# A change to a kernel

A Trainium2 kernel in raw Bass. Each change is traced through the code before it is run; then its result is given, and at the end why.

## The inputs

From the reference program:

~~~python
kernel_name = 'mk_flamingo_gated_d1_seqx_r4_c8a348'
~~~

The reference program's inputs, by name, type and shape:

~~~text
x: float32 [4, 512, 256]
ctx_1024: float32 [4, 512, 256]
g_xattn: float32 [1]
g_ffn: float32 [1]
L0_xattn_wq: float32 [1024, 256]
L0_xattn_wk: float32 [1024, 256]
L0_xattn_wv: float32 [1024, 256]
L0_xattn_wo: float32 [256, 1024]
L0_ffn_shared_up: float32 [2, 128, 256]
L0_ffn_shared_down: float32 [2, 256, 128]
L0_ffn_routed_up: float32 [16, 128, 256]
L0_ffn_routed_down: float32 [16, 256, 128]
L0_ffn_router_w: float32 [16, 256]
~~~

## The kernel

This version passes the check below.

~~~python
from contextlib import ExitStack
import numpy as np
from concourse import mybir
F32 = mybir.dt.float32
F32R = mybir.dt.float32r
ALU = mybir.AluOpType
ACT = mybir.ActivationFunctionType
AX_X = mybir.AxisListType.X
P = 128
B, L, D = 4, 512, 256
H, DH, W = 16, 64, 64
HALF = DH // 2
ROPE_BASE = 10000.0
KC = D // P
TT = L // P
G = 4
GD = G * DH
GROUPS = H // G
UNITS = B * GROUPS
CHUNKS = UNITS * G
NS, NR, TOPK = 2, 16, 4
NE = NS + NR
SENT = 8 - TOPK
EPS = 1e-5
SCALE = float(DH) ** -0.5
MASKED = -1e30
PIECE = KC * D
WPIECES = 4 * GROUPS
RAW = 4
def products(stationary, moving):
    (sh, sl), (mh, ml) = stationary, moving
    return ((sh, mh), (sh, ml), (sl, mh))
def build(nc, x_d, ctx_d, gx_d, gf_d, w_d, e_d, rw_d, cos_d, sin_d, mask_d, ident_d, out_d):
    with ExitStack() as ctx:
        def sb(name, shape, dt=F32):
            return ctx.enter_context(nc.sbuf_tensor(name, shape, dt))
        def sem(name):
            return ctx.enter_context(nc.semaphore(name))
        x = sb("x", [P, B, TT, D])
        wh = sb("wh", [P, NE, PIECE], F32R)
        wl = sb("wl", [P, NE, PIECE], F32R)
        raw = sb("raw", [P, RAW, PIECE])
        xTh = [sb(f"xTh{i}", [P, KC, L], F32R) for i in range(2)]
        xTl = [sb(f"xTl{i}", [P, KC, L], F32R) for i in range(2)]
        craw = sb("craw", [P, KC, L])
        cos = sb("cos", [P, L])
        sin = sb("sin", [P, 2, L])
        mask = sb("mask", [P, 2, P])
        ident = sb("ident", [P, P])
        xn = sb("xn", [P, TT, D])
        stats = sb("stats", [P, TT, 6])
        mv = sb("mv", [P, TT, 2])
        vare = sb("vare", [P, TT])
        rstd = sb("rstd", [P, TT])
        mhalf = sb("mhalf", [P, TT])
        gates_in = sb("gates_in", [P, 2])
        tg = sb("tg", [P, 2])
        rw = sb("rw", [P, KC, NR])
        rwh = sb("rwh", [P, KC, NR], F32R)
        rwl = sb("rwl", [P, KC, NR], F32R)
        sizes = dict(rot1=(2, 2, L), rot2=(2, 2, L), qT=(2, 2, L), kT=(2, 2, W + L),
                     v_al=(2, TT, GD), v_sh=(2, TT, GD))
        arena = sb("arena", [P, sum(int(np.prod(s)) for s in sizes.values())])
        cuts, at = {}, 0
        for name, (a, b, c) in sizes.items():
            cuts[name] = arena[:, at:at + a * b * c].rearrange("p (a b c) -> p a b c", a=a, b=b)
            at += a * b * c
        rot1, rot2 = cuts["rot1"], cuts["rot2"]
        qT, kT = cuts["qT"], cuts["kT"]
        v_al, v_sh = cuts["v_al"], cuts["v_sh"]
        gate_bc = arena[:, 0:NR * L].rearrange("p (e n) -> p e n", e=NR)
        sneg = sb("sneg", [P, 2, TT, P])
        prob = sb("prob", [P, 3, TT, P])
        pT = sb("pT", [P, 4, TT, P])
        nmax = sb("nmax", [P, 4, TT])
        rsum = sb("rsum", [P, 4, TT])
        rinv = sb("rinv", [P, 2, TT])
        oTh = sb("oTh", [P, 2, L], F32R)
        oTl = sb("oTl", [P, 2, L], F32R)
        act_g = sneg[:, :, :, :].rearrange("p a t c -> p a (t c)")
        act_f = prob[:, :, :, :].rearrange("p a t c -> p a (t c)")
        lmax = sb("lmax", [P, TT])
        lex = sb("lex", [P, TT, NR])
        lexp = sb("lexp", [P, TT, NR])
        lsum = sb("lsum", [P, TT])
        linv = sb("linv", [P, TT])
        pr = sb("pr", [P, TT, NR + SENT])
        top = sb("top", [P, TT, 8])
        rep = sb("rep", [P, TT, NR + SENT])
        gate = sb("gate", [P, TT, NR])
        gT = craw[0:NR, 0, :]
        gT_d = nc.dram_tensor("gate_scratch", (B, NR, L), F32).ap()
        ring = [ctx.enter_context(nc.psum_tensor(f"ring{i}", [P, 2, L], F32)) for i in range(2)]
        psS = [ctx.enter_context(nc.psum_tensor(f"psS{i}", [P, TT, P], F32)) for i in range(2)]
        psT = ctx.enter_context(nc.psum_tensor("psT", [P, TT, P], F32))
        psO = ctx.enter_context(nc.psum_tensor("psO", [P, L], F32))
        in_x = [sem(f"in_x{b}") for b in range(B)]
        in_ctx = sem("in_ctx")
        in_raw = [sem(f"in_raw{i}") for i in range(RAW)]
        in_ident, in_rope = sem("in_ident"), sem("in_rope")
        in_const = sem("in_const")
        pool_init = sem("pool_init")
        w_hi = sem("w_hi")
        w_lo_v = sem("w_lo_v")
        w_lo_p = sem("w_lo_p")
        rw_hi, rw_lo = sem("rw_hi"), sem("rw_lo")
        c_hi, c_lo = sem("c_hi"), sem("c_lo")
        tg_done = sem("tg_done")
        ln_stat = sem("ln_stat")
        ln_rstd = sem("ln_rstd")
        ln_norm = sem("ln_norm")
        xT_pe, xT_hi, xT_lo = sem("xT_pe"), sem("xT_hi"), sem("xT_lo")
        qk_pe = [sem("q_pe"), sem("k_pe")]
        qk_mul = [sem("q_mul"), sem("k_mul")]
        qk_add = [sem("q_add"), sem("k_add")]
        q_in = [sem(f"q_in{i}") for i in range(2)]
        k_in = [sem(f"k_in{i}") for i in range(2)]
        v_pe, v_out = sem("v_pe"), sem("v_out")
        v_in = [sem(f"v_in{i}") for i in range(2)]
        s_pe, s_max, s_exp = sem("s_pe"), sem("s_max"), sem("s_exp")
        s_inv, s_norm = sem("s_inv"), sem("s_norm")
        p_pe, p_out = sem("p_pe"), sem("p_out")
        oT_pe, oT_hi, oT_lo = sem("oT_pe"), sem("oT_hi"), sem("oT_lo")
        y_pe, y_out = sem("y_pe"), sem("y_out")
        dve_link, pool_link = sem("dve_link"), sem("pool_link")
        r_pe, r_sub, r_exp, r_gate = sem("r_pe"), sem("r_sub"), sem("r_exp"), sem("r_gate")
        gT_pe, gT_out, gT_dram = sem("gT_pe"), sem("gT_out"), sem("gT_dram")
        gate_in = [sem(f"gate_in{i}") for i in range(NR)]
        up_pe, f_gelu, f_mul = sem("up_pe"), sem("f_gelu"), sem("f_mul")
        f_hi, f_lo, down_pe = sem("f_hi"), sem("f_lo"), sem("down_pe")
        z_out, out_done = sem("z_out"), sem("out_done")
        def slot(i):
            return i if i < NE else i - NE
        def expert_piece(e):
            return WPIECES + e
        prologue = [("ctx", 0), ("w", 0), ("w", 1), ("stat", 0), ("norm", 0), ("k", 0), ("w", 2),
                    ("xT", 0), ("v", 0), ("q", 0), ("w", 3), ("w", 4), ("w", 5), ("k", 1), ("v", 1),
                    ("w", 6), ("w", 7)]
        steps = []
        for c in range(CHUNKS + 4):
            u, k = divmod(c, 4)
            b, g = divmod(u, GROUPS)
            jobs = []
            if k == 0 and u + 1 < UNITS:
                jobs.append(("q", u + 1))
            if k == 1 and 1 <= u and u + 1 < UNITS:
                jobs.append(("k", u + 1))
            if k == 1 and g == 2 and b + 1 < B:
                jobs.append(("xT", b + 1))
            if k == 2 and 1 <= u and u + 1 < UNITS:
                jobs.append(("v", u + 1))
            if k == 3 and u >= 1:
                jobs.append(("y", u - 1))
            if k == 3 and g == 2 and b + 1 < B:
                jobs.append(("ctx", b + 1))
            if u < 2 and k >= 2:
                jobs += [("w", 8 + 4 * u + 2 * (k - 2)), ("w", 9 + 4 * u + 2 * (k - 2))]
            if k == 3 and g == 1 and b + 1 < B:
                jobs.append(("stat", b + 1))
            if k == 0 and g == 2 and b + 1 < B:
                jobs.append(("norm", b + 1))
            jobs += {(UNITS - 3, 1): [("stat", B)], (UNITS - 3, 3): [("norm", B)],
                     (UNITS - 2, 1): [("xT", B)], (UNITS - 2, 2): [("r", 0)],
                     (UNITS - 1, 0): [("gT", 0)]}.get((u, k), [])
            if (u, k) == (UNITS - 4, 0):
                jobs += [("w", expert_piece(e)) for e in range(NS)]
            if k == 0 and u >= UNITS - 2:
                first = NS + 4 * (u - (UNITS - 2))
                jobs += [("w", expert_piece(e)) for e in range(first, first + 4)]
            steps.append((c, jobs))
        attended = {2 * p + 4: p for p in range(CHUNKS // 2)}
        experts = [(b, e) for b in range(B) for e in range(NE)]
        N = len(experts)
        after = {n: [] for n in range(N + 2)}
        after[0] += [("w", expert_piece(e)) for e in range(NE - 4, NE)]
        for b in range(B - 1):
            for e, kind in ((1, "stat"), (2, "norm"), (4, "xT"), (7, "r"), (10, "gT")):
                after[b * NE + e].append((kind, b + 1 + (B if kind in ("stat", "norm", "xT") else 0)))
        for b in range(B):
            after[b * NE + NE + 1].append(("z", b))
        in_ring = ("xT", "q", "k", "v", "y", "r", "gT")
        jobs_a = [j for jobs in [prologue] + [jobs for _, jobs in steps] for j in jobs]
        ring_jobs = [j for j in jobs_a if j[0] in in_ring]
        ring_at = {j: n for n, j in enumerate(ring_jobs)}
        def banks(job):
            if job in ring_at:
                r = ring[ring_at[job] % 2]
                return [r[:, 0, :], r[:, 1, :]]
            return [psT[:, :, :].rearrange("p t c -> p (t c)"),
                    psO[:, :]]
        def both_banks(job):
            return ring[ring_at[job] % 2]
        def released(job):
            kind, n = job
            return {"xT": (xT_lo, n + 1), "q": (qk_mul[0], n + 1), "k": (qk_mul[1], n + 1),
                    "v": (v_out, n + 1), "y": (y_out, n + 1),
                    "r": (r_sub, n + 1), "gT": (gT_out, n + 1)}[kind]
        def fillings(u):
            return u // 2 + 1
        def side(j):
            return 0 if j < B else (j - B) % 2
        def wait_w_lo(eng, i):
            if i < 3:
                eng.wait_ge(w_lo_v, i + 1)
            else:
                eng.wait_ge(w_lo_p, i - 2)
        def wait_slot_free(eng, i):
            if i >= NE:
                g, m = divmod(slot(i), 4)
                eng.wait_ge(y_pe if m == 3 else v_pe, (B - 1) * GROUPS + g + 1)
        consts = 16 * 4
        block = ctx.enter_context(nc.Block())
        @block.sync
        def _(sp):
            def load_piece(i):
                if i >= RAW:
                    sp.wait_ge(w_hi, i - RAW + 1)
                    wait_w_lo(sp, i - RAW)
                src = w_d[i] if i < WPIECES else e_d[i - WPIECES]
                sp.dma_start(raw[:, i % RAW, :], src).then_inc(in_raw[i % RAW], 16)
            def load_ctx(b):
                if b:
                    sp.wait_ge(c_lo, b)
                sp.dma_start(craw[:, :, :], ctx_d[b]).then_inc(in_ctx, 16)
            def lay_heads(u, is_k):
                sp.wait_ge(qk_add[is_k], u + 1)
                if u >= 2:
                    sp.wait_ge(s_pe, G * (u - 1))
                if is_k and u < 2:
                    sp.wait_ge(pool_init, 1)
                for h in range(G):
                    for half in range(2):
                        row = (h % 2) * DH + half * HALF
                        dst = (kT[row:row + HALF, u % 2, h // 2, W:W + L] if is_k
                               else qT[row:row + HALF, u % 2, h // 2, :])
                        sp.dma_start(dst, rot1[h * HALF:(h + 1) * HALF, int(is_k), half, :]
                                     ).then_inc((k_in if is_k else q_in)[u % 2], 16)
            def shift_values(u):
                sp.wait_ge(v_out, u + 1)
                sp.dma_start(v_sh[W:P, u % 2, :, :], v_al[0:W, u % 2, :, :]).then_inc(v_in[u % 2], 16)
                sp.dma_start(v_sh[0:W, u % 2, 1:TT, :],
                             v_al[W:P, u % 2, 0:TT - 1, :]).then_inc(v_in[u % 2], 16)
            def spread_gates(b):
                sp.wait_ge(gT_out, b + 1)
                sp.dma_start(gT_d[b], gT).then_inc(gT_dram, 16)
                sp.wait_ge(gT_dram, 16 * (b + 1))
                for r in range(NR):
                    if b:
                        sp.wait_ge(f_mul, (b - 1) * NR + r + 1)
                    elif r == 0:
                        sp.wait_ge(s_pe, CHUNKS)
                    sp.dma_start(gate_bc[:, r, :],
                                 gT_d[b, r].partition_broadcast(P)).then_inc(gate_in[r], 16)
            load_ctx(0)
            sp.dma_start(x[:, 0, :, :], x_d[0]).then_inc(in_x[0], 16)
            load_piece(0)
            sp.dma_start(ident[:, :], ident_d).then_inc(in_ident, 16)
            load_piece(1)
            load_piece(2)
            sp.dma_start(cos[:, :], cos_d).then_inc(in_rope, 16)
            sp.dma_start(sin[:, :, :], sin_d).then_inc(in_rope, 16)
            load_piece(3)
            for dst, src in ((mask[:, :, :], mask_d), (rw[:, :, :], rw_d),
                             (gates_in[:, 0:1], gx_d.partition_broadcast(P)),
                             (gates_in[:, 1:2], gf_d.partition_broadcast(P))):
                sp.dma_start(dst, src).then_inc(in_const, 16)
            for b in range(1, B):
                sp.dma_start(x[:, b, :, :], x_d[b]).then_inc(in_x[b], 16)
            def store(b):
                sp.wait_ge(z_out, b + 1)
                sp.dma_start(out_d[b], x[:, b, :, :]).then_inc(out_done, 16)
            def do(job):
                kind, n = job
                if kind == "w" and n + RAW < WPIECES + NE:
                    load_piece(n + RAW)
                elif kind == "ctx" and n + 1 < B:
                    load_ctx(n + 1)
                elif kind in "qk":
                    lay_heads(n, kind == "k")
                elif kind == "v":
                    shift_values(n)
                elif kind == "gT":
                    spread_gates(n)
                elif kind == "z":
                    store(n)
            for job in jobs_a + [j for n in range(N + 2) for j in after[n]]:
                do(job)
            sp.wait_ge(out_done, 16 * B)
        @block.gpsimd
        def _(pool):
            links = [0]
            def link(ins):
                links[0] += 1
                ins.then_inc(pool_link, 1)
                pool.wait_ge(pool_link, links[0])
            pool.memset(kT[:, :, :, 0:W], 0.0)
            pool.memset(v_sh[0:W, :, 0, :], 0.0)
            pool.memset(pr[:, :, NR:], -1.0)
            pool.memset(mhalf[:, :], -0.5).then_inc(pool_init, 1)
            pool.wait_ge(pool_init, 1)
            def do(job):
                kind, n = job
                if kind == "w" and n >= 3:
                    pool.wait_ge(w_hi, n + 1)
                    pool.tensor_tensor(wl[:, slot(n), :], raw[:, n % RAW, :],
                                       wh[:, slot(n), :].bitcast(F32),
                                       ALU.subtract).then_inc(w_lo_p, 1)
                elif kind == "ctx" and n:
                    pool.wait_ge(c_hi, n + 1)
                    pool.tensor_tensor(xTl[1][:, :, :], craw[:, :, :], xTh[1][:, :, :].bitcast(F32),
                                       ALU.subtract).then_inc(c_lo, 1)
                elif kind in "qk":
                    i = "qk".index(kind)
                    pool.wait_ge(qk_mul[i], n + 1)
                    pool.tensor_tensor(rot1[:, i, :, :], rot1[:, i, :, :], rot2[:, i, :, :],
                                       ALU.add).then_inc(qk_add[i], 1)
                elif kind == "stat":
                    pool.wait_ge(ln_stat, n + 1)
                    link(pool.tensor_scalar(vare[:, :], mv[:, :, 1], EPS, None, ALU.add))
                    pool.tensor_tensor(rstd[:, :], vare[:, :], mhalf[:, :],
                                       ALU.pow).then_inc(ln_rstd, 1)
            for job in jobs_a + [j for n in range(N + 2) for j in after[n]]:
                do(job)
        @block.scalar
        def _(act):
            def round_bank_pair(dst, job, ready, done):
                act.wait_ge(ready, job[1] + 1)
                two = banks(job)
                if job in ring_at:
                    act.activation(dst[:, :, :], both_banks(job)[:, :, :], ACT.Copy).then_inc(done, 1)
                else:
                    act.activation(dst[:, 0, :], two[0], ACT.Copy)
                    act.activation(dst[:, 1, :], two[1], ACT.Copy).then_inc(done, 1)
            def do(job):
                kind, n = job
                if kind == "w":
                    act.wait_ge(in_raw[n % RAW], 16 * (n // RAW + 1))
                    wait_slot_free(act, n)
                    act.activation(wh[:, slot(n), :], raw[:, n % RAW, :], ACT.Copy).then_inc(w_hi, 1)
                elif kind == "ctx":
                    act.wait_ge(in_ctx, 16 * (n + 1))
                    if n:
                        act.wait_ge(v_pe, GROUPS * n)
                    act.activation(xTh[1][:, :, :], craw[:, :, :], ACT.Copy).then_inc(c_hi, 1)
                elif kind == "xT":
                    round_bank_pair(xTh[side(n)], job, xT_pe, xT_hi)
                elif kind == "v":
                    act.wait_ge(v_pe, n + 1)
                    if n >= 2:
                        act.wait_ge(oT_pe, 2 * (n - 1))
                        act.wait_ge(v_in[n % 2], 32 * (fillings(n) - 1))
                    act.activation(v_al[:, n % 2, :, :].rearrange("p t d -> p (t d)"),
                                   both_banks(job)[:, :, :].rearrange("p a n -> p (a n)"),
                                   ACT.Copy).then_inc(v_out, 1)
                elif kind == "r":
                    act.wait_ge(r_sub, n + 1)
                    act.activation(lexp[:, :, :], lex[:, :, :], ACT.Exp).then_inc(r_exp, 1)
            def softmax_numerator(c):
                act.wait_ge(s_max, c + 1)
                if c >= 3:
                    act.wait_ge(p_pe, c - 2)
                for t in range(TT):
                    last = act.activation(prob[:, c % 3, t, :], sneg[:, c % 2, t, :], ACT.Exp,
                                          bias=nmax[:, c % 4, t:t + 1], scale=-1.0,
                                          accum_out=rsum[:, c % 4, t:t + 1])
                last.then_inc(s_exp, 1)
            def copy_transposed(c):
                act.wait_ge(p_pe, c + 1)
                if c >= 4:
                    act.wait_ge(oT_pe, c // 2 - 1)
                act.activation(pT[:, c % 4, :, :], psT[:, :, :], ACT.Copy).then_inc(p_out, 1)
            def round_att(p):
                act.wait_ge(oT_pe, p + 1)
                if p >= 2:
                    act.wait_ge(y_pe, p // 2)
                act.activation(oTh[:, p % 2, :], psO[:, :], ACT.Copy).then_inc(oT_hi, 1)
            for job in prologue:
                do(job)
            act.wait_ge(in_const, consts)
            act.activation(tg[:, :], gates_in[:, :], ACT.Tanh).then_inc(tg_done, 1)
            act.activation(rwh[:, :, :], rw[:, :, :], ACT.Copy).then_inc(rw_hi, 1)
            for c, jobs in steps:
                if 3 <= c <= CHUNKS + 2:
                    copy_transposed(c - 3)
                if c < CHUNKS:
                    softmax_numerator(c)
                if c in attended:
                    round_att(attended[c])
                for job in jobs:
                    do(job)
            def gelu(n):
                act.wait_ge(up_pe, n + 1)
                if n >= 2:
                    act.wait_ge(f_lo, n - 1)
                act.activation(act_g[:, n % 2, :], ring[(n // 2) % 2][:, n % 2, :],
                               ACT.Gelu).then_inc(f_gelu, 1)
            def round_gated(n):
                b, e = experts[n]
                if e < NS:
                    act.wait_ge(f_gelu, n + 1)
                else:
                    act.wait_ge(f_mul, b * NR + e - NS + 1)
                if n < 2:
                    act.wait_ge(y_pe, UNITS)
                else:
                    act.wait_ge(down_pe, n - 1)
                src = act_g if e < NS else act_f
                act.activation(oTh[:, n % 2, :], src[:, n % 2, :], ACT.Copy).then_inc(f_hi, 1)
            for n in range(N + 2):
                if n < N:
                    gelu(n)
                if 1 <= n <= N:
                    round_gated(n - 1)
                for job in after[n]:
                    do(job)
        @block.vector
        def _(dve):
            links = [0]
            def link(ins):
                links[0] += 1
                ins.then_inc(dve_link, 1)
                dve.wait_ge(dve_link, links[0])
            def rest_bank_pair(dst, hi, job, hi_done, done):
                dve.wait_ge(hi_done, job[1] + 1)
                two = banks(job)
                if job in ring_at:
                    dve.tensor_tensor(dst[:, :, :], both_banks(job)[:, :, :], hi[:, :, :].bitcast(F32),
                                      ALU.subtract).then_inc(done, 1)
                else:
                    dve.tensor_tensor(dst[:, 0, :], two[0], hi[:, 0, :].bitcast(F32), ALU.subtract)
                    dve.tensor_tensor(dst[:, 1, :], two[1], hi[:, 1, :].bitcast(F32),
                                      ALU.subtract).then_inc(done, 1)
            def statistics(j):
                b = j % B
                if j < B:
                    dve.wait_ge(in_x[b], 16)
                else:
                    dve.wait_ge(y_out, GROUPS * (b + 1))
                for t in range(TT):
                    last = dve.bn_stats(stats[:, t, :], x[:, b, t, :])
                link(last)
                for t in range(TT):
                    last = dve.bn_aggr(mv[:, t, :], stats[:, t, :])
                last.then_inc(ln_stat, 1)
            def normalise(j):
                dve.wait_ge(ln_rstd, j + 1)
                if j:
                    dve.wait_ge(xT_pe, j)
                for t in range(TT):
                    last = dve.tensor_scalar(xn[:, t, :], x[:, j % B, t, :], mv[:, t, 0:1],
                                             rstd[:, t:t + 1], ALU.subtract, ALU.mult)
                last.then_inc(ln_norm, 1)
            def rotate(job):
                kind, u = job
                i = "qk".index(kind)
                dve.wait_ge(qk_pe[i], u + 1)
                if u == 0:
                    dve.wait_ge(in_rope, 32)
                else:
                    dve.wait_ge((k_in if kind == "k" else q_in)[(u - 1) % 2],
                                16 * 2 * G * fillings(u - 1))
                both = both_banks(job)
                dve.tensor_tensor(rot1[:, i, :, :], both[:, :, :],
                                  cos[:, :].unsqueeze(1).to_broadcast([P, 2, L]), ALU.mult)
                dve.tensor_tensor(rot2[:, i, :, :], both[:, ::-1, :], sin[:, :, :],
                                  ALU.mult).then_inc(qk_mul[i], 1)
            def router(b):
                job = ("r", b)
                logits = banks(job)[0][:, 0:TT * NR].rearrange("p (t e) -> p t e", t=TT)
                dve.wait_ge(r_pe, b + 1)
                link(dve.tensor_reduce(lmax[:, :], logits, AX_X, ALU.max))
                dve.tensor_tensor(lex[:, :, :], logits,
                                  lmax[:, :].unsqueeze(2).to_broadcast([P, TT, NR]),
                                  ALU.subtract).then_inc(r_sub, 1)
                dve.wait_ge(r_exp, b + 1)
                link(dve.tensor_reduce(lsum[:, :], lexp[:, :, :], AX_X, ALU.add))
                link(dve.reciprocal(linv[:, :], lsum[:, :]))
                if b == 0:
                    dve.wait_ge(pool_init, 1)
                link(dve.tensor_tensor(pr[:, :, 0:NR], lexp[:, :, :],
                                       linv[:, :].unsqueeze(2).to_broadcast([P, TT, NR]), ALU.mult))
                for t in range(TT):
                    last = dve.max(top[:, t, :], pr[:, t, 0:NR])
                link(last)
                link(dve.memset(top[:, :, TOPK:8], -1.0))
                for t in range(TT):
                    last = dve.match_replace(rep[:, t, :], top[:, t, :], pr[:, t, :], -2.0)
                link(last)
                if b:
                    dve.wait_ge(gT_pe, b)
                dve.scalar_tensor_tensor(gate[:, :, :], rep[:, :, 0:NR], -1.5, pr[:, :, 0:NR],
                                         ALU.is_lt, ALU.mult).then_inc(r_gate, 1)
            def do(job):
                kind, n = job
                if kind == "w" and n < 3:
                    dve.wait_ge(w_hi, n + 1)
                    dve.tensor_tensor(wl[:, slot(n), :], raw[:, n % RAW, :],
                                      wh[:, slot(n), :].bitcast(F32), ALU.subtract
                                      ).then_inc(w_lo_v, 1)
                elif kind == "ctx" and n == 0:
                    dve.wait_ge(c_hi, 1)
                    dve.tensor_tensor(xTl[1][:, :, :], craw[:, :, :], xTh[1][:, :, :].bitcast(F32),
                                      ALU.subtract).then_inc(c_lo, 1)
                elif kind == "stat":
                    statistics(n)
                elif kind == "norm":
                    normalise(n)
                elif kind == "xT":
                    rest_bank_pair(xTl[side(n)], xTh[side(n)], job, xT_hi, xT_lo)
                elif kind in "qk":
                    rotate(job)
                elif kind == "y":
                    b = n // GROUPS
                    dve.wait_ge(y_pe, n + 1)
                    if n:
                        dve.wait_ge(y_out, n)
                    else:
                        dve.wait_ge(tg_done, 1)
                    dve.scalar_tensor_tensor(x[:, b, :, :].rearrange("p t d -> p (t d)"),
                                             both_banks(job)[:, :, :].rearrange("p a n -> p (a n)"),
                                             tg[:, 0:1], x[:, b, :, :].rearrange("p t d -> p (t d)"),
                                             ALU.mult, ALU.add).then_inc(y_out, 1)
                elif kind == "r":
                    router(n)
                elif kind == "gT":
                    dve.wait_ge(gT_pe, n + 1)
                    if n:
                        dve.wait_ge(gT_dram, 16 * n)
                    dve.tensor_copy(gT, banks(job)[0][0:NR, :]).then_inc(gT_out, 1)
                elif kind == "z":
                    dve.wait_ge(down_pe, NE * (n + 1))
                    for i in range(2):
                        last = dve.scalar_tensor_tensor(
                            x[:, n, 2 * i:2 * i + 2, :].rearrange("p t d -> p (t d)"),
                            psS[i][:, :, :].rearrange("p t c -> p (t c)"), tg[:, 1:2],
                            x[:, n, 2 * i:2 * i + 2, :].rearrange("p t d -> p (t d)"),
                            ALU.mult, ALU.add)
                    last.then_inc(z_out, 1)
            def score_max(c):
                dve.wait_ge(s_pe, c + 1)
                if c == 0:
                    dve.wait_ge(in_const, consts)
                if c >= 2:
                    dve.wait_ge(s_exp, c - 1)
                for t in range(TT):
                    last = dve.tensor_tensor_reduce(sneg[:, c % 2, t, :], psS[c % 2][:, t, :],
                                                    mask[:, min(t, 1), :], -SCALE, -MASKED * 1e3,
                                                    ALU.add, ALU.min, nmax[:, c % 4, t:t + 1])
                last.then_inc(s_max, 1)
            def divide(c):
                dve.wait_ge(s_exp, c + 1)
                if c:
                    dve.wait_ge(s_norm, c)
                dve.reciprocal(rinv[:, c % 2, :], rsum[:, c % 4, :]).then_inc(s_inv, 1)
                dve.wait_ge(s_inv, c + 1)
                dve.tensor_tensor(prob[:, c % 3, :, :], prob[:, c % 3, :, :],
                                  rinv[:, c % 2, :].unsqueeze(2).to_broadcast([P, TT, P]),
                                  ALU.mult).then_inc(s_norm, 1)
            def rest_att(p):
                dve.wait_ge(oT_hi, p + 1)
                dve.tensor_tensor(oTl[:, p % 2, :], psO[:, :], oTh[:, p % 2, :].bitcast(F32),
                                  ALU.subtract).then_inc(oT_lo, 1)
            for job in prologue:
                do(job)
            dve.wait_ge(rw_hi, 1)
            dve.tensor_tensor(rwl[:, :, :], rw[:, :, :], rwh[:, :, :].bitcast(F32),
                              ALU.subtract).then_inc(rw_lo, 1)
            for c, jobs in steps:
                if c < CHUNKS:
                    score_max(c)
                if 1 <= c <= CHUNKS:
                    divide(c - 1)
                if c in attended:
                    rest_att(attended[c])
                for job in jobs:
                    do(job)
            def gated(n):
                b, e = experts[n]
                r = e - NS
                dve.wait_ge(f_gelu, n + 1)
                dve.wait_ge(gate_in[r], 16 * (b + 1))
                dve.wait_ge(f_hi, n - 1)
                dve.tensor_tensor(act_f[:, n % 2, :], act_g[:, n % 2, :], gate_bc[:, r, :],
                                  ALU.mult).then_inc(f_mul, 1)
            def rest_gated(n):
                b, e = experts[n]
                dve.wait_ge(f_hi, n + 1)
                src = act_g if e < NS else act_f
                dve.tensor_tensor(oTl[:, n % 2, :], src[:, n % 2, :], oTh[:, n % 2, :].bitcast(F32),
                                  ALU.subtract).then_inc(f_lo, 1)
            for n in range(N + 2):
                if n < N and experts[n][1] >= NS:
                    gated(n)
                if 1 <= n <= N:
                    rest_gated(n - 1)
                for job in after[n]:
                    do(job)
        @block.tensor
        def _(pe):
            def product(out, stationary, moving, start=True, stop=True, check=False):
                n = len(stationary)
                for i, (s, m) in enumerate(zip(stationary, moving)):
                    for j, (a, b) in enumerate(products(s, m)):
                        last = pe.matmul(out, a, b, start=start and i == 0 and j == 0,
                                         stop=stop and i == n - 1 and j == 2,
                                         skip_group_check=check)
                return last
            def weights(i):
                pe.wait_ge(w_hi, i + 1)
                wait_w_lo(pe, i)
            def cols(i, a, n):
                return wh[:, slot(i), a:a + n], wl[:, slot(i), a:a + n]
            def claim(job):
                if job in ring_at:
                    if ring_at[job] >= 2:
                        pe.wait_ge(*released(ring_jobs[ring_at[job] - 2]))
                elif job[0] == "xT":
                    pe.wait_ge(p_out, CHUNKS)
                    pe.wait_ge(oT_lo, CHUNKS // 2)
                    if job[1] > B + 1:
                        pe.wait_ge(gT_out, job[1] - B)
                elif job[0] == "r":
                    pe.wait_ge(xT_lo, B + job[1] + 1)
                elif job[0] == "gT":
                    pe.wait_ge(r_sub, job[1] + 1)
            def do(job):
                kind, n = job
                if kind not in in_ring:
                    return
                claim(job)
                two = banks(job)
                if kind == "xT":
                    if n == 0:
                        pe.wait_ge(in_ident, 16)
                    pe.wait_ge(ln_norm, n + 1)
                    for kc in range(KC):
                        for t in range(TT):
                            last = pe.transpose(two[kc][:, t * P:(t + 1) * P],
                                                xn[:, t, kc * P:(kc + 1) * P], ident[:, :])
                    last.then_inc(xT_pe, 1)
                elif kind in "qk":
                    b, g = divmod(n, GROUPS)
                    i = 4 * g + (0 if kind == "k" else 2)
                    weights(i)
                    if kind == "q":
                        pe.wait_ge(xT_lo, b + 1)
                    else:
                        pe.wait_ge(c_lo, b + 1)
                    X = 0 if kind == "q" else 1
                    for half in range(2):
                        last = product(two[half], [cols(i, kc * D + half * P, P) for kc in range(KC)],
                                       [(xTh[X][:, kc, :], xTl[X][:, kc, :]) for kc in range(KC)])
                    last.then_inc(qk_pe["qk".index(kind)], 1)
                elif kind == "v":
                    b, g = divmod(n, GROUPS)
                    i = 4 * g + 1
                    weights(i)
                    pe.wait_ge(c_lo, b + 1)
                    for t in range(TT):
                        last = product(two[t // 2][:, (t % 2) * GD:(t % 2 + 1) * GD],
                                       [(xTh[1][:, kc, t * P:(t + 1) * P],
                                         xTl[1][:, kc, t * P:(t + 1) * P]) for kc in range(KC)],
                                       [cols(i, kc * D, D) for kc in range(KC)])
                    last.then_inc(v_pe, 1)
                elif kind == "y":
                    i = 4 * (n % GROUPS) + 3
                    weights(i)
                    pe.wait_ge(oT_lo, 2 * (n + 1))
                    for t in range(TT):
                        last = product(two[t // 2][:, (t % 2) * D:(t % 2 + 1) * D],
                                       [(oTh[:, j, t * P:(t + 1) * P], oTl[:, j, t * P:(t + 1) * P])
                                        for j in range(2)],
                                       [cols(i, j * D, D) for j in range(2)])
                    last.then_inc(y_pe, 1)
                elif kind == "r":
                    pe.wait_ge(rw_lo, 1)
                    pe.wait_ge(xT_lo, B + n + 1)
                    X = side(B + n)
                    for t in range(TT):
                        last = product(two[0][:, t * NR:(t + 1) * NR],
                                       [(xTh[X][:, kc, t * P:(t + 1) * P],
                                         xTl[X][:, kc, t * P:(t + 1) * P]) for kc in range(KC)],
                                       [(rwh[:, kc, :], rwl[:, kc, :]) for kc in range(KC)])
                    last.then_inc(r_pe, 1)
                elif kind == "gT":
                    pe.wait_ge(r_gate, n + 1)
                    for t in range(TT):
                        last = pe.transpose(two[0][0:NR, t * P:(t + 1) * P], gate[:, t, :], ident[:, :])
                    last.then_inc(gT_pe, 1)
            def scores(c):
                u, h = divmod(c, G)
                rows = slice((h % 2) * DH, (h % 2) * DH + DH)
                if h == 0:
                    pe.wait_ge(q_in[u % 2], 16 * 2 * G * fillings(u))
                    pe.wait_ge(k_in[u % 2], 16 * 2 * G * fillings(u))
                if c >= 2:
                    pe.wait_ge(s_max, c - 1)
                for blk in range(L // W):
                    t, e = divmod(blk, 2)
                    last = pe.matmul(psS[c % 2][e * W:(e + 1) * W, t, :],
                                     qT[rows, u % 2, h // 2, blk * W:(blk + 1) * W],
                                     kT[rows, u % 2, h // 2, blk * W:(blk + 2) * W],
                                     start=True, stop=True)
                last.then_inc(s_pe, 1)
            def transpose_probs(c):
                pe.wait_ge(s_norm, c + 1)
                if c:
                    pe.wait_ge(p_out, c)
                for t in range(TT):
                    last = pe.transpose(psT[:, t, :], prob[:, c % 3, t, :], ident[:, :])
                last.then_inc(p_pe, 1)
            def values(p):
                u, pair = divmod(p, 2)
                pe.wait_ge(p_out, 2 * p + 2)
                if pair == 0:
                    pe.wait_ge(v_out, u + 1)
                    pe.wait_ge(v_in[u % 2], 32 * fillings(u))
                if p:
                    pe.wait_ge(oT_lo, p)
                else:
                    pe.wait_ge(pool_init, 1)
                for blk in range(L // W):
                    t, e = divmod(blk, 2)
                    v = v_al if e else v_sh
                    for h in range(2):
                        head = 2 * pair + h
                        last = pe.matmul(psO[h * DH:(h + 1) * DH, blk * W:(blk + 1) * W],
                                         v[:, u % 2, t, head * DH:(head + 1) * DH],
                                         pT[:, (2 * p + h) % 4, t, e * W:(e + 1) * W],
                                         start=True, stop=True)
                last.then_inc(oT_pe, 1)
            for job in prologue:
                do(job)
            for c, jobs in steps:
                if c < CHUNKS:
                    scores(c)
                if c in attended:
                    values(attended[c])
                for job in jobs:
                    do(job)
                if 2 <= c <= CHUNKS + 1:
                    transpose_probs(c - 2)
            def up(n):
                b, e = experts[n]
                i = expert_piece(e)
                if b == 0:
                    weights(i)
                if n < 4:
                    pe.wait_ge(*released(ring_jobs[-1]))
                    pe.wait_ge(*released(ring_jobs[-2]))
                else:
                    pe.wait_ge(f_gelu, n - 3)
                if e == 0:
                    pe.wait_ge(xT_lo, B + b + 1)
                X = side(B + b)
                product(ring[(n // 2) % 2][:, n % 2, :], [cols(i, kc * P, P) for kc in range(KC)],
                        [(xTh[X][:, kc, :], xTl[X][:, kc, :]) for kc in range(KC)]
                        ).then_inc(up_pe, 1)
            def down(n):
                b, e = experts[n]
                i = expert_piece(e)
                pe.wait_ge(f_lo, n + 1)
                if e == 0:
                    if b:
                        pe.wait_ge(z_out, b)
                    else:
                        pe.wait_ge(s_max, CHUNKS)
                for t in range(TT):
                    last = product(psS[t // 2][:, 2 * (t % 2):2 * (t % 2) + 2, :].rearrange("p a c -> p (a c)"),
                                   [(oTh[:, n % 2, t * P:(t + 1) * P], oTl[:, n % 2, t * P:(t + 1) * P])],
                                   [cols(i, D, D)], start=(e == 0 and t % 2 == 0), stop=(e == NE - 1),
                                   check=True)
                last.then_inc(down_pe, 1)
            for n in range(N + 2):
                if n < N:
                    up(n)
                if n >= 2:
                    down(n - 2)
                for job in after[n]:
                    do(job)
_OUT = ((B, L, D), "float32")
def tables():
    freqs = (1.0 / np.float32(ROPE_BASE) ** (np.arange(0, DH, 2, dtype=np.float32) / np.float32(DH)))
    ang = np.arange(L, dtype=np.float32)[:, None] * freqs.astype(np.float32)[None, :]
    cos, sin = (np.ascontiguousarray(np.tile(f(ang).astype(np.float32).T, (G, 1))) for f in (np.cos, np.sin))
    r = np.arange(P)[:, None] % W
    c = np.arange(P)[None, :]
    seen = np.where(c < W, c >= r, c - W <= r)
    first = seen & ~((np.arange(P)[:, None] < W) & (c < W))
    mask = np.stack([np.where(m, 0.0, MASKED) for m in (first, seen)], 1).astype(np.float32)
    return cos, np.ascontiguousarray(np.stack([-sin, sin], 1)), mask, np.eye(P, dtype=np.float32)
def kernel(x, ctx_1024, g_xattn, g_ffn, L0_xattn_wq, L0_xattn_wk, L0_xattn_wv, L0_xattn_wo,
           L0_ffn_shared_up, L0_ffn_shared_down, L0_ffn_routed_up, L0_ffn_routed_down,
           L0_ffn_router_w):
    import concourse.bacc as bacc
    from concourse.bass_utils import run_bass_kernel_spmd
    def a(v):
        return np.asarray(v)
    xt = a(x).reshape(B, TT, P, D).transpose(0, 2, 1, 3)
    ct = a(ctx_1024).reshape(B, L, KC, P).transpose(0, 3, 2, 1)
    wq, wk = (a(w).reshape(GROUPS, G, HALF, 2, KC, P).transpose(0, 5, 4, 3, 1, 2).reshape(GROUPS, P, PIECE)
              for w in (L0_xattn_wq, L0_xattn_wk))
    wv = a(L0_xattn_wv).reshape(GROUPS, GD, KC, P).transpose(0, 3, 2, 1).reshape(GROUPS, P, PIECE)
    wo = a(L0_xattn_wo).reshape(D, GROUPS, 2, P).transpose(1, 3, 2, 0).reshape(GROUPS, P, PIECE)
    w = np.stack([wk, wv, wq, wo], 1).reshape(WPIECES, P, PIECE)
    up = np.concatenate([a(L0_ffn_shared_up), a(L0_ffn_routed_up)]).reshape(NE, P, KC, P)
    up = up.transpose(0, 3, 2, 1).reshape(NE, P, D)
    down = np.concatenate([a(L0_ffn_shared_down), a(L0_ffn_routed_down)]).transpose(0, 2, 1)
    e = np.concatenate([up, down], 2)
    rw = a(L0_ffn_router_w).reshape(NR, KC, P).transpose(2, 1, 0)
    cos, sin, mask, ident = tables()
    arrays = dict(x=xt, ctx=ct, gx=a(g_xattn), gf=a(g_ffn), w=w, e=e, rw=rw, cos=cos, sin=sin,
                  mask=mask, ident=ident)
    arrays = {f"in_{k}": np.ascontiguousarray(v) for k, v in arrays.items()}
    nc = bacc.Bacc("TRN2", target_bir_lowering=False, num_devices=1)
    args = [nc.dram_tensor(k, v.shape, F32, kind="ExternalInput").ap() for k, v in arrays.items()]
    args.append(nc.dram_tensor("out", (B, P, TT, D), F32, kind="ExternalOutput").ap())
    build(nc, *args)
    got = run_bass_kernel_spmd(nc, [arrays], core_ids=[0]).results[0]["out"]
    return np.asarray(got).reshape(B, P, TT, D).transpose(0, 2, 1, 3).reshape(B, L, D)
~~~

## The check

Each version is built for the chip and then run in the instruction-level simulator with its race detector on. The run must end, and the outputs must be finite and agree with the reference within bounds. A version can fail by a data race, a semaphore race, a deadlock, NaN or inf, wrong values, a read of memory that it has not written, or a refusal by the build. The simulator fills memory that was never written with NaN and refuses most reads of bytes that still belong to an earlier tile.

## Change 1, to the kernel above

~~~diff
--- before.py
+++ after.py
@@ -9,7 +9,7 @@
 P = 128
 B, L, D = 4, 512, 256
 H, DH, W = 16, 64, 64
-HALF = DH // 2
+QUAD = 32
 ROPE_BASE = 10000.0
 KC = D // P
 TT = L // P
@@ -44,7 +44,7 @@
         xTl = [sb(f"xTl{i}", [P, KC, L], F32R) for i in range(2)]
         craw = sb("craw", [P, KC, L])
         cos = sb("cos", [P, L])
-        sin = sb("sin", [P, 2, L])
+        sin = sb("sin", [P, L])
         mask = sb("mask", [P, 2, P])
         ident = sb("ident", [P, P])
         xn = sb("xn", [P, TT, D])
@@ -58,14 +58,14 @@
         rw = sb("rw", [P, KC, NR])
         rwh = sb("rwh", [P, KC, NR], F32R)
         rwl = sb("rwl", [P, KC, NR], F32R)
-        sizes = dict(rot1=(2, 2, L), rot2=(2, 2, L), qT=(2, 2, L), kT=(2, 2, W + L),
+        sizes = dict(swap=(2, 2, L), qT=(2, 2, L), kT=(2, 2, W + L), spare=(1, 2, 896),
                      v_al=(2, TT, GD), v_sh=(2, TT, GD))
         arena = sb("arena", [P, sum(int(np.prod(s)) for s in sizes.values())])
         cuts, at = {}, 0
         for name, (a, b, c) in sizes.items():
             cuts[name] = arena[:, at:at + a * b * c].rearrange("p (a b c) -> p a b c", a=a, b=b)
             at += a * b * c
-        rot1, rot2 = cuts["rot1"], cuts["rot2"]
+        swap = cuts["swap"]
         qT, kT = cuts["qT"], cuts["kT"]
         v_al, v_sh = cuts["v_al"], cuts["v_sh"]
         gate_bc = arena[:, 0:NR * L].rearrange("p (e n) -> p e n", e=NR)
@@ -111,10 +111,9 @@
         ln_norm = sem("ln_norm")
         xT_pe, xT_hi, xT_lo = sem("xT_pe"), sem("xT_hi"), sem("xT_lo")
         qk_pe = [sem("q_pe"), sem("k_pe")]
+        qk_swap = [sem("q_swap"), sem("k_swap")]
         qk_mul = [sem("q_mul"), sem("k_mul")]
-        qk_add = [sem("q_add"), sem("k_add")]
-        q_in = [sem(f"q_in{i}") for i in range(2)]
-        k_in = [sem(f"k_in{i}") for i in range(2)]
+        qk_rot = [sem("q_rot"), sem("k_rot")]
         v_pe, v_out = sem("v_pe"), sem("v_out")
         v_in = [sem(f"v_in{i}") for i in range(2)]
         s_pe, s_max, s_exp = sem("s_pe"), sem("s_max"), sem("s_exp")
@@ -222,19 +221,6 @@
                 if b:
                     sp.wait_ge(c_lo, b)
                 sp.dma_start(craw[:, :, :], ctx_d[b]).then_inc(in_ctx, 16)
-            def lay_heads(u, is_k):
-                sp.wait_ge(qk_add[is_k], u + 1)
-                if u >= 2:
-                    sp.wait_ge(s_pe, G * (u - 1))
-                if is_k and u < 2:
-                    sp.wait_ge(pool_init, 1)
-                for h in range(G):
-                    for half in range(2):
-                        row = (h % 2) * DH + half * HALF
-                        dst = (kT[row:row + HALF, u % 2, h // 2, W:W + L] if is_k
-                               else qT[row:row + HALF, u % 2, h // 2, :])
-                        sp.dma_start(dst, rot1[h * HALF:(h + 1) * HALF, int(is_k), half, :]
-                                     ).then_inc((k_in if is_k else q_in)[u % 2], 16)
             def shift_values(u):
                 sp.wait_ge(v_out, u + 1)
                 sp.dma_start(v_sh[W:P, u % 2, :, :], v_al[0:W, u % 2, :, :]).then_inc(v_in[u % 2], 16)
@@ -258,7 +244,7 @@
             load_piece(1)
             load_piece(2)
             sp.dma_start(cos[:, :], cos_d).then_inc(in_rope, 16)
-            sp.dma_start(sin[:, :, :], sin_d).then_inc(in_rope, 16)
+            sp.dma_start(sin[:, :], sin_d).then_inc(in_rope, 16)
             load_piece(3)
             for dst, src in ((mask[:, :, :], mask_d), (rw[:, :, :], rw_d),
                              (gates_in[:, 0:1], gx_d.partition_broadcast(P)),
@@ -275,8 +261,6 @@
                     load_piece(n + RAW)
                 elif kind == "ctx" and n + 1 < B:
                     load_ctx(n + 1)
-                elif kind in "qk":
-                    lay_heads(n, kind == "k")
                 elif kind == "v":
                     shift_values(n)
                 elif kind == "gT":
@@ -311,9 +295,12 @@
                                        ALU.subtract).then_inc(c_lo, 1)
                 elif kind in "qk":
                     i = "qk".index(kind)
+                    dst = qT[:, n % 2, :, :] if kind == "q" else kT[:, n % 2, :, W:]
+                    pool.wait_ge(qk_swap[i], n + 1)
+                    link(pool.tensor_tensor(swap[:, i, :, :], swap[:, i, :, :],
+                                            sin[:, :].unsqueeze(1).to_broadcast([P, 2, L]), ALU.mult))
                     pool.wait_ge(qk_mul[i], n + 1)
-                    pool.tensor_tensor(rot1[:, i, :, :], rot1[:, i, :, :], rot2[:, i, :, :],
-                                       ALU.add).then_inc(qk_add[i], 1)
+                    pool.tensor_tensor(dst, dst, swap[:, i, :, :], ALU.add).then_inc(qk_rot[i], 1)
                 elif kind == "stat":
                     pool.wait_ge(ln_stat, n + 1)
                     link(pool.tensor_scalar(vare[:, :], mv[:, :, 1], EPS, None, ALU.add))
@@ -454,15 +441,18 @@
                 kind, u = job
                 i = "qk".index(kind)
                 dve.wait_ge(qk_pe[i], u + 1)
+                if u:
+                    dve.wait_ge(qk_rot[i], u)
+                dve.stream_shuffle(swap[:, i, :, :], both_banks(job)[:, :, :],
+                                   [(lane + QUAD // 2) % QUAD for lane in range(QUAD)]
+                                   ).then_inc(qk_swap[i], 1)
                 if u == 0:
                     dve.wait_ge(in_rope, 32)
-                else:
-                    dve.wait_ge((k_in if kind == "k" else q_in)[(u - 1) % 2],
-                                16 * 2 * G * fillings(u - 1))
-                both = both_banks(job)
-                dve.tensor_tensor(rot1[:, i, :, :], both[:, :, :],
-                                  cos[:, :].unsqueeze(1).to_broadcast([P, 2, L]), ALU.mult)
-                dve.tensor_tensor(rot2[:, i, :, :], both[:, ::-1, :], sin[:, :, :],
+                if u >= 2:
+                    dve.wait_ge(s_pe, G * (u - 1))
+                dst = qT[:, u % 2, :, :] if kind == "q" else kT[:, u % 2, :, W:]
+                dve.tensor_tensor(dst, both_banks(job)[:, :, :],
+                                  cos[:, :].unsqueeze(1).to_broadcast([P, 2, L]),
                                   ALU.mult).then_inc(qk_mul[i], 1)
             def router(b):
                 job = ("r", b)
@@ -691,8 +681,8 @@
                 u, h = divmod(c, G)
                 rows = slice((h % 2) * DH, (h % 2) * DH + DH)
                 if h == 0:
-                    pe.wait_ge(q_in[u % 2], 16 * 2 * G * fillings(u))
-                    pe.wait_ge(k_in[u % 2], 16 * 2 * G * fillings(u))
+                    pe.wait_ge(qk_rot[0], u + 1)
+                    pe.wait_ge(qk_rot[1], u + 1)
                 if c >= 2:
                     pe.wait_ge(s_max, c - 1)
                 for blk in range(L // W):
@@ -782,13 +772,16 @@
 def tables():
     freqs = (1.0 / np.float32(ROPE_BASE) ** (np.arange(0, DH, 2, dtype=np.float32) / np.float32(DH)))
     ang = np.arange(L, dtype=np.float32)[:, None] * freqs.astype(np.float32)[None, :]
-    cos, sin = (np.ascontiguousarray(np.tile(f(ang).astype(np.float32).T, (G, 1))) for f in (np.cos, np.sin))
+    row = np.arange(P)
+    ang = ang[:, row % DH // QUAD * (QUAD // 2) + row % (QUAD // 2)].T
+    cos = np.ascontiguousarray(np.cos(ang).astype(np.float32))
+    sin = np.sin(ang).astype(np.float32) * np.where(row % QUAD < QUAD // 2, -1, 1).astype(np.float32)[:, None]
     r = np.arange(P)[:, None] % W
     c = np.arange(P)[None, :]
     seen = np.where(c < W, c >= r, c - W <= r)
     first = seen & ~((np.arange(P)[:, None] < W) & (c < W))
     mask = np.stack([np.where(m, 0.0, MASKED) for m in (first, seen)], 1).astype(np.float32)
-    return cos, np.ascontiguousarray(np.stack([-sin, sin], 1)), mask, np.eye(P, dtype=np.float32)
+    return cos, np.ascontiguousarray(sin), mask, np.eye(P, dtype=np.float32)
 def kernel(x, ctx_1024, g_xattn, g_ffn, L0_xattn_wq, L0_xattn_wk, L0_xattn_wv, L0_xattn_wo,
            L0_ffn_shared_up, L0_ffn_shared_down, L0_ffn_routed_up, L0_ffn_routed_down,
            L0_ffn_router_w):
@@ -798,7 +791,8 @@
         return np.asarray(v)
     xt = a(x).reshape(B, TT, P, D).transpose(0, 2, 1, 3)
     ct = a(ctx_1024).reshape(B, L, KC, P).transpose(0, 3, 2, 1)
-    wq, wk = (a(w).reshape(GROUPS, G, HALF, 2, KC, P).transpose(0, 5, 4, 3, 1, 2).reshape(GROUPS, P, PIECE)
+    wq, wk = (a(w).reshape(GROUPS, 2, 2, DH // QUAD, QUAD // 2, 2, KC, P)
+              .transpose(0, 7, 6, 1, 2, 3, 5, 4).reshape(GROUPS, P, PIECE)
               for w in (L0_xattn_wq, L0_xattn_wk))
     wv = a(L0_xattn_wv).reshape(GROUPS, GD, KC, P).transpose(0, 3, 2, 1).reshape(GROUPS, P, PIECE)
     wo = a(L0_xattn_wo).reshape(D, GROUPS, 2, P).transpose(1, 3, 2, 0).reshape(GROUPS, P, PIECE)
~~~

### Trace

1. Hunks in order.
 - `HALF` becomes `QUAD = 32`.
 - `sin` shrinks from [P,2,L] to [P,L].
 - The arena drops `rot1`/`rot2` for `swap` and adds `spare=(1,2,896)`.
 - The semaphores `qk_add`, `q_in`, `k_in` go; `qk_swap`, `qk_rot` arrive.
 - SP loses `lay_heads` and its job branch, and the `sin` DMA changes shape.
 - Pool's q/k job now multiplies `swap` by `sin`, then adds into `qT`/`kT`.
 - DVE's `rotate` becomes a `stream_shuffle` of the ring banks into `swap`, then a multiply by `cos` into `qT`/`kT`.
 - PE's `scores` waits on `qk_rot`.
 - Host tables and the `wq`/`wk` layout change.

2. Arena. `swap` takes 2·2·512 = 2048 floats, `qT` 2048, `kT` 2·2·576 = 2304 and `spare` 1792, which is 8192 in all. `gate_bc` covers `arena[:, 0:NR * L]` = 8192, so it ends exactly where `v_al` begins. Before the change those first four pieces took 8448, so the arena total falls by 256 floats and `sin` gives up 512 more. Space is no concern.

3. Does the new weight layout match the rows that `scores` slices? The reshape gives (group, pair, head in pair, quad, j16, parity, KC, P), and 4·2·2·2·16·2 = 1024 rows. The transpose gives columns kc·256 + pair·128 + head·64 + quad·32 + parity·16 + j. PE writes `two[half]` from `kc * D + half * P`, so bank = pair. `rows` starts at (h%2)·64 with index `h // 2`, which agrees. Q and K use the same order inside a head, so the dot product is unchanged.

4. Table values. Row 0 has frequency 0, row 16 has 0, row 32 has 16 and row 63 has 16+15 = 31: `row % DH // QUAD * 16 + row % 16` is right. Even elements sit in lanes 0-15 with sign -1 and receive the odd partner, giving e·cos - o·sin. Lanes 16-31 give o·cos + e·sin. The list (lane+16)%32 is its own inverse, so source or destination reading makes no difference. Both tables stay float32.

5. Is the shuffle legal? Input and output are [P,2,512] fp32, PSUM to SBUF. The Trainium skill's VectorE table lists `STREAM_SHUFFLE` at 1× for fp32 and in its PSUM column, and VectorE may read PSUM. A single PSUM tensor input is within the rule. GpSimd's new operands are `swap`, `sin`, `qT`, `kT`, all in SBUF, so its lack of a PSUM port does not matter.

6. Reuse of `swap`. For unit u DVE waits `qk_rot[i], u` before shuffling. That count comes from Pool's add of unit u-1, its last reader. At u=0 there is no earlier reader. For u=5 the wait is 5, reached after the fifth add. The overwrite is ordered.

7. Reuse of `qT`/`kT`. At u=2 DVE waits `s_pe` >= 4, meaning all four heads of unit 0 are scored. At u=15 it waits 56, which covers units 0 to 13. Slot u%2 is free in both cases. The multiply increments `qk_mul`, and Pool waits n+1 before its in-place add. PE waits `qk_rot` u+1 on both tensors. The result chain holds.

8. The removed waits of `lay_heads` were `qk_add`, `s_pe` and `pool_init`. The `s_pe` wait moved to DVE. The zeros in `kT[..., 0:W]` were covered by `pool_init`; Pool itself now executes `pool.wait_ge(pool_init, 1)` before any job, and its later `qk_rot[1]` increment reaches PE. Those columns are disjoint from `W:`, so DVE's write there needs no wait.

9. Pool's own read-after-write on `swap` is inside `link(...)`, which increments `pool_link` and waits for it. The ring bank is released by `qk_mul`, incremented by the second of DVE's two bank reads, as before; the shuffle precedes it on a strict FIFO.

10. Who orders the new Pool read of `sin`? The writer is `sp.dma_start(sin[:, :], sin_d).then_inc(in_rope, 16)`. The only `in_rope` wait is DVE's `dve.wait_ge(in_rope, 32)` at u == 0. In `rotate` that wait now stands after `stream_shuffle(...).then_inc(qk_swap[i], 1)`. Pool's sequence for ("k", 0) is `pool.wait_ge(qk_swap[i], n + 1)`, then the multiply that reads `sin`, and only afterwards `pool.wait_ge(qk_mul[i], n + 1)`. The increment that carries the `in_rope` knowledge is `qk_mul`, one instruction too late.

11. Could another chain bring `in_rope` to Pool? Pool's earlier waits are `pool_init`, `ln_stat` >= 1 (from `in_x[0]`) and `pool_link`. `qk_swap[1]` = 1 rests on `qk_pe[1]` >= 1, which rests on `w_hi` 1, `w_lo_v` 1 and `c_lo` 1, so on `in_raw[0]` and `in_ctx`. DVE's preceding jobs add `w_hi` 2 (`in_raw[1]`), `in_x[0]` and `ln_rstd`. None includes `in_rope`. The `sin` DMA is issued from SP after pieces 0 to 2 and `cos`, but the skill's DMA page says completion is not FIFO per issuing engine, and only the full semaphore count shows that data landed. Even a late arrival of one of these earlier transfers would prove nothing about `sin`.

12. Scope of this. Before the change both `cos` and `sin` were read by DVE after its own wait. Now the first K multiply on Pool is unordered with the 256 KiB DMA write. For ("q", 0) Pool has already passed `qk_mul[1]` >= 1 in its k job, so that read and all later ones are ordered. One pair of accesses is exposed, on every schedule as far as ordering goes. Whether stale bytes are really read depends on timing: `sin` may well have landed by then.

13. Deadlock. DVE rotate(u) waits only for Pool's previous add and for scores of unit u-2, both earlier in their programs. At step c=4u, rotate(u+1) needs `s_pe` 4u, reached at chunk 4u-1. In the q/k jobs Pool's waits on `qk_swap` and `qk_mul` are on DVE instructions already ahead. In `spread_gates`, `s_pe` at `CHUNKS` implies every `qk_rot`, so `gate_bc` over `swap` is safe. No cycle appears.

14. Weighing. Layout, tables, arena and slot reuse all come out right. The single fault is the read of `sin` in Pool's first K job, with no path from `in_rope`. A race detector should report it as two unordered accesses; a never-written read would need the DMA to be actually late, and wrong values rank behind that. The forecast is a data race on `sin`.

Verdict before the run: it fails with a data race (chance of passing: 4 in 100).

### Result

The version failed with a data race.

~~~text
RaceCondition: Single-core race (core 0)
READ(sin) without proper synchronization with prior op WRITE(sin) that updates in_rope to 32, but this READ only waited on in_rope >= 0. The prior op is SDMA packets on HWDGE queue of SP (qSPDynamicHW) engines 0,1,2,3,4,5,6,7,8,9,10,11,12,13,14,15 (#7 on engine 0).
Prior Instruction I-59 :  SP DMACopy out=[dt.float32@sin_set:[[512, 128], [1, 512]]] in=[dt.float32@in_sin_set:[[512, 128], [1, 512]]] queue=qSPDynamicHW mode=Copy oob_is_err=True cce_op=AluOpType.bypass single_packet=False ant_dge_precooked=True  update:S[in_rope]+=16
Current Instruction I-358 :  PL TensorTensor wait:S[k_swap]>=1 out=[dt.float32@arena_set+1024:[[12288, 128], [1, 1024]]] in=[dt.float32@arena_set+1024:[[12288, 128], [1, 1024]], dt.float32@sin_set:[[512, 128], [0, 2], [1, 512]]] op=AluOpType.mult  update:S[pool_link]++1
~~~

## Trying a fix

Step 10 found it: I-358 is Pool's multiply for ("k", 0), which waited on `k_swap` >= 1 but on `in_rope` only >= 0, while I-59 writes `sin` and brings `in_rope` to 32. A direct Pool wait supplies the missing order and leaves the shuffle free.

~~~diff
--- before.py
+++ after.py
@@ -298,4 +298,6 @@
                     dst = qT[:, n % 2, :, :] if kind == "q" else kT[:, n % 2, :, W:]
                     pool.wait_ge(qk_swap[i], n + 1)
+                    if n == 0:
+                        pool.wait_ge(in_rope, 32)
                     link(pool.tensor_tensor(swap[:, i, :, :], swap[:, i, :, :],
                                             sin[:, :].unsqueeze(1).to_broadcast([P, 2, L]), ALU.mult))
~~~

The count 32 is the sum of the `cos` and `sin` loads, so Pool's first multiply now follows both; later reads follow in program order. SP issues both loads before any wait, so no cycle arises, and no space is added. The semaphore only grows to 32. What remains is a fault the first stop hid, in the shuffle's lanes or the in-place adds; steps 3 to 9 hold on recount, so a pass is likely. Chance of passing: 89 in 100.

The patched version passed the check.

The run confirms the missing order: with Pool's wait for 32, the check passes, though the patched version was not run on a chip. The patch cures the fault. It holds that first multiply for `cos` too, since both loads share `in_rope`; at ("q", 0) the wait adds nothing. Moving DVE's `dve.wait_ge(in_rope, 32)` above `stream_shuffle` would also mend it, but would hold the first shuffle as well.

## Why change 1 failed

The Trainium skill's DMA page decides it: only the full semaphore count shows that the data has landed. Before the change DVE read both tables after its own wait, and Pool read neither.

On a chip the same gap lets Pool multiply by bytes of `sin` that have not landed, giving a wrong K for unit 0. Whether the DMA would be late enough is not run.

The trace in hindsight. Steps 10 and 11 decided it and hold: one placed the wait on the wrong side of the increment, the other closed the remaining routes. Recounted: `swap`, `qT`, `kT` and `spare` give 8192, and with `v_al` and `v_sh` 12288, the row length in the message; the `sin` DMA is 256 KiB; the `s_pe` wait at u=15 is 56. Step 13 is too narrow where it says that rotate(u) waits only for Pool's previous add and the scores of unit u-2: it also waits for `qk_pe`, and at u == 0 for `in_rope`. Its finding of no deadlock stands. The patched version keeps the layout, tables, shuffle and slot reuse of steps 2 to 9, and it passed, so the simulator shows no fault in them; the shuffle from PSUM on a chip is not run.

To carry over. When work that reads a DMA-loaded table moves to another engine, look for a chain of waits from the table's DMA to the new read. The reading engine may wait for the DMA itself, as in the patch, or it may wait for an increment that already follows such a wait; a wait that stands after that increment orders nothing for the reader.
